# A change to a kernel

A Trainium2 kernel in raw Bass. Each change is traced through the code before it is run; then its result is given, and at the end why.

## The kernel

This version passes the check below. Parts that the changes do not touch are left out, as marked.

~~~python
from contextlib import ExitStack
import concourse.bass as bass
from concourse import mybir
ALU = mybir.AluOpType
ACT = mybir.ActivationFunctionType
AX_X = mybir.AxisListType.X
F32 = mybir.dt.float32
F32R = mybir.dt.float32r
BF16 = mybir.dt.bfloat16
I32 = mybir.dt.int32
U32 = mybir.dt.uint32
P = 128
class Chain:
    def __init__(self, eng, sem):
        self.eng, self.sem, self.n = eng, sem, 0
# ... lines 16 to 19 left out
class Region:
    def __init__(self, nc, start):
        self.nc, self.at = nc, -(-start // 32) * 32
    def __call__(self, name, shape, dt=F32):
        t = self.nc.alloc_sbuf_tensor_at(name, shape, dt, offset=self.at)
        size = mybir.dt.size(dt)
        for n in shape[1:]:
            size *= n
        self.at += -(-size // 32) * 32
        assert self.at <= self.nc.sbuf_usable_end, (name, self.at, self.nc.sbuf_usable_end)
        return t
def ds(start, size):
    return bass.ds(start, size)
def gps_layer(nc, x, src, dst, edge_weight, gnn_W, gnn_alpha, W_qkv, R_feat, W_out, b_out,
              gate_w, gate_b, w1, b1, w2, b2, out):
    N, D = x.shape
    E = src.shape[0]
    HD, FD = R_feat.shape
    NH = D // HD
    NE, _, HID = w1.shape
# ... lines 40 to 42 left out
    TP = 125
    T = N // TP
    KD = D // P
    NF = NH * FD
    assert T * TP == N and TOPK == 2
    GC, WIN = 5, 26
    GE = GC * P
    FULL = E // GE
    TAIL = E - FULL * GE
    KEYS = T * WIN
    RING = 2
    PSR = 3
    GPI = 6
    TURNS = -(-E // (GE * GPI))
# ... lines 57 to 63 stand in the diff
    ROWS = 2 * SB
    TRASH = NE * ROWS
    HT = HID // P
    CH = 4
# ... lines 68 to 71 left out
    assert SLOTS >= CAP and CH == KD and WR == NCH
    xg_rows = nc.dram_tensor("xg_rows", (TRASH + TOPK * N, D), F32, kind="Internal").ap()
    y_rows = nc.dram_tensor("y_rows", (NE * ROWS, D), F32, kind="Internal").ap()
    ctx = ExitStack()
    with ctx:
        def sem(name):
            return ctx.enter_context(nc.semaphore(name))
        bank = [ctx.enter_context(nc.psum_tensor(f"bank{i}", [P, 512], F32)) for i in range(8)]
        keep = Region(nc, nc.sbuf_base)
        X = keep("X", [TP, T + 1, D])
        ident = keep("ident", [P, P])
        ones_f = keep("ones_f", [P, 1])
        ones_b = keep("ones_b", [TP, TP], BF16)
        tri_b = keep("tri_b", [TP, TP], BF16)
        b1T = keep("b1T", [P, NE * HT])
        b2T = keep("b2T", [P, NE * KD])
# ... lines 88 to 106 stand in the diff
        iota_r = graph("iota_r", [P, P])
        iota_k = graph("iota_k", [P, KEYS])
        col_r = graph("col_r", [P, G, GC])
        col_key = graph("col_key", [P, G, GC])
        col_w = graph("col_w", [P, G, GC, 2])
        col_blk = graph("col_blk", [P, G, GC])
        col_dst = graph("col_dst", [P, G, GC])
        first_dst = graph("first_dst", [1, G], I32)
# ... lines 115 to 122 stand in the diff
        k_min = graph("k_min", [TP, NF])
# ... lines 124 to 144 stand in the diff
        row_w = first("row_w", [G, GE])
        valid = first("valid", [G, GE])
        src_f = first("src_f", [G, GE])
        dst_f = first("dst_f", [G, GE])
        blk_i = first("blk_i", [G, GE], I32)
        blk_f = first("blk_f", [G, GE])
        r_f = first("r_f", [G, GE])
        rel = first("rel", [G, GE])
        inside = first("inside", [G, GE])
        key_f = first("key_f", [G, GE])
        w_hi = first("w_hi", [G, GE], F32R)
        w_lo = first("w_lo", [G, GE])
        n_in = first("n_in", [G, 1])
        gw_row = first("gw_row", [NE, D])
        Rbd = first("Rbd", [P, 2 * FD])
        b1_row = first("b1_row", [NE * HT, P])
        b2_row = first("b2_row", [NE * KD, P])
# ... lines 162 to 182 stand in the diff
        pr = moe("pr", shp)
        cmp_gt = moe("cmp_gt", [TP, T * NE, NE])
        cmp_eq = moe("cmp_eq", [TP, T * NE, NE])
        lower_e = moe("lower_e", [TP, NE, NE])
        rank = moe("rank", flat)
        is_k = moe("is_k", [TP, TOPK, T * NE])
        routed = moe("routed", flat)
        wm = moe("wm", flat)
        bits = moe("bits", [TP, 3, NE], I32)
        thr = moe("thr", [TP, NE], I32)
        next_bits = moe("next_bits", [TP, 3, NE], I32)
        cand = moe("cand", [TP, 3, NE], I32)
        next_cand = moe("next_cand", [TP, 3, NE], I32)
        over = moe("over", [TP, 3, T * NE], BF16)
        n_over = moe("n_over", [TP, 3, NE])
        grown = moe("grown", [TP, 3, NE])
        more = moe("more", [TP, NE], I32)
        above = moe("above", flat, BF16)
        tied = moe("tied", flat, BF16)
        room = moe("room", [TP, 2, NE])
        fits = moe("fits", [TP, 2, T * NE])
        sel = moe("sel", flat, BF16)
        first_row = moe("first_row", flat)
        slot = moe("slot", [TP, 2, T * NE])
        p_sel = moe("p_sel", flat)
        trash = moe("trash", [TP, TOPK * T])
        pick = moe("pick", [TP, 3, TOPK, T * NE])
# ... lines 210 to 215 stand in the diff
        yT = em("yT", [P, KD, SLOTS])
        y_cross = em("y_cross", [P, KD, SLOTS])
        y = em("y", [SB, 2, D])
        hid = em("hid", [P, HT, 2 * SLOTS], F32R)
        pre = em("pre", [P, 4, SLOTS])
        gel = em("gel", [P, 4, SLOTS])
        cm = Region(nc, keep.at)
        got = cm("got", [TP, 4, TOPK, D])
        part = cm("part", [TP, 4, D])
        res = cm("res", [TP, 4, D])
        rows_zeroed = sem("rows_zeroed"); edges_in = sem("edges_in"); x_in = sem("x_in")
        qk_in = sem("qk_in"); r_in = sem("r_in"); g_in = sem("g_in"); v_in = sem("v_in")
        small_in = sem("small_in"); wo_in = sem("wo_in"); bo_in = sem("bo_in")
        ident_made = sem("ident_made"); consts_made = sem("consts_made"); A_step = sem("A_step")
        xg_zeroed = sem("xg_zeroed")
# ... lines 231 to 233 left out
        h_out = sem("h_out"); h_ready = sem("h_ready"); v_out = sem("v_out"); v_ready = sem("v_ready")
        k_out = sem("k_out"); kmin_ready = sem("kmin_ready"); kexp_ready = sem("kexp_ready")
        kf_ready = sem("kf_ready"); q_out = sem("q_out"); qmin_ready = sem("qmin_ready")
        qexp_ready = sem("qexp_ready"); qt_ready = sem("qt_ready"); kv_out = sem("kv_out")
        away_ready = sem("away_ready"); square_ready = sem("square_ready")
# ... lines 239 to 250 stand in the diff
        scattered = sem("scattered")
        raw_in = [sem(f"raw_in{i}") for i in range(WR)]
        w_hi_ready = sem("w_hi_ready"); w_lo_ready = sem("w_lo_ready"); w_end_hi = sem("w_end_hi"); w_end_ready = sem("w_end_ready"); piece_out = sem("piece_out")
        xg_in = sem("xg_in"); xgT_out = sem("xgT_out"); x_hi_ready = sem("x_hi_ready"); x_lo_ready = sem("x_lo_ready")
        hid_out = sem("hid_out"); pre_ready = sem("pre_ready"); hid_hi_ready = sem("hid_hi_ready")
        hid_lo_ready = sem("hid_lo_ready"); gelu_done = sem("gelu_done"); y_cross_ready = sem("y_cross_ready"); yT_ready = sem("yT_ready")
        y_out = sem("y_out"); y_ready = sem("y_ready"); y_stored = sem("y_stored")
# ... lines 258 to 264 stand in the diff
        S_SMALL = S_GT + KD
        N_SETUP = S_SMALL + 1
        block = ctx.enter_context(nc.Block())
        def bc(ap, shape):
            return ap.to_broadcast(shape)
        def row3(t):
            return t[:, :].rearrange("g (c p) -> g c p", c=GC)
        @block.sync
        def _(sp):
# ... lines 274 to 277 left out
            sp.dma_start(raw_qk[:], W_qkv[:, 0:2 * D].rearrange("(k p) n -> p k n", p=P)).then_inc(qk_in, 16)
# ... lines 279 to 281 left out
            for p in (slice(0, 112), slice(112, TP)):
                sp.dma_start(X[p, 0:T, :], x.rearrange("(t p) d -> p t d", p=TP)[p]).then_inc(x_in, 16)
            sp.dma_start(raw_g[:], gnn_W.rearrange("(k p) n -> p k n", p=P)).then_inc(g_in, 16)
            sp.dma_start(Wcat[:, :, D:2 * D], W_qkv[:, 2 * D:3 * D].rearrange("(k p) n -> p k n", p=P)).then_inc(v_in, 16)
            sp.dma_start(Wo[:], W_out.rearrange("(k p) n -> p k n", p=P)).then_inc(wo_in, 16)
            sp.dma_start(bo_all[:], b_out.partition_broadcast(TP)).then_inc(bo_in, 16)
            sp.dma_start(xg_rows[0:TRASH, :].rearrange("(b p) d -> p b d", p=SB),
                         bc(zero_rows[:, :].unsqueeze(1), [SB, TRASH // SB, D])).then_inc(xg_zeroed, 16)
            sp.wait_ge(x2_ready, T)
# ... lines 291 to 296 left out
            def load_xg(e):
                sp.dma_start(xg[:], xg_rows[ds(e * ROWS, ROWS), :].rearrange("(c p) d -> p c d", p=SB)).then_inc(xg_in, 16)
            def store_y(e):
                sp.wait_ge(y_ready, 2 * e + 4)
                sp.dma_start(y_rows[ds(e * ROWS, ROWS), :].rearrange("(c p) d -> p c d", p=SB), y[:]).then_inc(y_stored, 16)
# ... lines 302 to 316 left out
            sp.wait_ge(xg_zeroed, 16)
# ... lines 318 to 333 left out
        def _(pool):
# ... lines 335 to 338 left out
            g.memset(ident[:], 0.0).then_inc(ident_made, 1)
# ... lines 340 to 361 left out
            g.memset(A[:], 0.0).then_inc(A_step, 1)
            def distances(gi, s):
                g.tensor_tensor(away[:, s], bc(iota_k[:, :].unsqueeze(1), [P, GC, KEYS]),
                                bc(col_key[:, ds(gi, 1), :].rearrange("p a c -> p (a c)").unsqueeze(2), [P, GC, KEYS]),
                                ALU.subtract).then_inc(away_ready, 1)
            pool.wait_ge(act_setup, S_MAP)
            for s in range(RING):
                distances(s, s)
            with pool.Fori(1, G // RING) as n:
                for s in range(RING):
                    pool.wait_ge(key_ready, n * RING + (s + 1 - RING))
                    distances(n * RING + s, s)
            pool.wait_ge(x2_ready, T)
            g.memset(lower_e[:], 1.0).then_inc(route_consts, 1)
            pool.wait_ge(route_consts, 1)
            g.affine_select(out=lower_e[:], in_=lower_e[:], compare_op=ALU.is_gt, fill=0.0, base=0,
                            pattern=[[1, NE], [-1, NE]], channel_multiplier=0).then_inc(route_consts, 1)
            g.iota(first_row[:], [[0, T], [ROWS, NE]], base=0, channel_multiplier=0, allow_small_or_imprecise_dtypes=True)
# ... lines 380 to 385 stand in the diff
                    g.indirect_dma_start(out=xg_rows, out_offset=bass.IndirectOffsetOnAxis(ap=scat_idx[:, k * T + t:k * T + t + 1], axis=0),
                                         in_=xn2[:, t, :], in_offset=None).then_inc(scattered, 16)
            with pool.Fori(0, NE * NP // WR) as n:
                for c in range(WR):
                    pool.wait_ge(w_hi_ready, (n * WR + c) * (CH - 1) + 1)
                    g.tensor_tensor(parts[:, c, 0, CH - 1, :], raw[:, c, CH - 1, :], bc(zero_c[:, 0:1], [P, 512]), ALU.add).then_inc(w_end_hi, 1)
                    pool.wait_ge(w_hi_ready, (n * WR + c) * (CH - 1) + (CH - 1))
                    g.tensor_tensor(parts[:, c, 1, CH - 2, :], raw[:, c, CH - 2, :], parts[:, c, 0, CH - 2, :].bitcast(F32), ALU.subtract)
                    pool.wait_ge(w_end_hi, n * WR + (c + 1))
                    g.tensor_tensor(parts[:, c, 1, CH - 1, :], raw[:, c, CH - 1, :], parts[:, c, 0, CH - 1, :].bitcast(F32),
                                    ALU.subtract).then_inc(w_end_ready, 1)
# ... lines 397 to 405 left out
        def _(pe):
            mm, tr = nc.tensor.matmul, nc.tensor.transpose
# ... lines 408 to 419 left out
            pe.wait_ge(edge_step, EDGE_STEPS)
# ... lines 421 to 428 left out
            mm(ps[0:1, 128:129], n_in[:], ones_f[0:G, :], start=True, stop=True).then_inc(pe_setup, 1)
# ... lines 430 to 454 left out
            PT, PA, PB, PKV, PKS = bank[3], bank[4], bank[5], bank[6], bank[7]
# ... lines 456 to 461 left out
            def group(gi, s):
                pe.wait_ge(src_ready, gi + 1)
                pe.wait_ge(key_ready, gi + 1)
                products(bank[s % PSR], s % RING).then_inc(grp_out, 1)
            def tile_work(i, first):
                G_ = lambda s: group(i * GPI + s, s)
                pe.wait_ge(xn_ready, i + 1)
                for k in range(KD):
                    last = tr(PT[:, k * TP:(k + 1) * TP], xn[:, k * P:(k + 1) * P], ident[0:TP, 0:TP])
# ... lines 471 to 473 left out
                def project(ps, cols, ks):
                    for k in ks:
                        last = mm(ps, xnT[:, k, :], Wcat[:, k, cols], start=(k == 0), stop=(k == KD - 1))
                    return last
                project(PA[0:TP, :], slice(0, D), (0, 1))
                G_(1)
                project(PA[0:TP, :], slice(0, D), (2, 3)).then_inc(h_out, 1)
                project(PB[0:TP, :], slice(D, 2 * D), (0,))
                G_(2)
# ... lines 483 to 489 stand in the diff
                for m in range(2):
                    for k in range(KD):
                        last = mm(PB[:, m * TP:(m + 1) * TP], Mq[:, k, m * P:(m + 1) * P], xnT[:, k, :],
# ... lines 493 to 496 left out
                for m in range(2):
                    mm(PKV[:, m * 256:(m + 1) * 256], Kf[:, m * P:(m + 1) * P], V[:, m * 256:(m + 1) * 256],
                       start=(first and m == 0), stop=False, skip_group_check=True)
                    last = mm(PKS[:, m:m + 1], Kf[:, m * P:(m + 1) * P], ones_f[0:TP, :],
                              start=(first and m == 0), stop=False, skip_group_check=True)
# ... lines 502 to 504 left out
            with pe.Fori(1, T) as i:
                tile_work(i, False)
            with pe.Fori(T, TURNS) as i:
                for s in range(GPI):
                    group(i * GPI + s, s)
            some = pe.value_load(flag[0:1, 0:1], min_val=0, max_val=G * GE)
            with pe.If(some):
                pe.nop().then_inc(gen_out, 1)
# ... lines 513 to 554 stand in the diff
                mm(bank[0][0:TP, 0:3 * T * NE], ones_b[:], over[:, :, :].rearrange("p j f -> p (j f)"),
                   start=True, stop=True).then_inc(over_out, 1)
            def ranks(ps, mask):
                mm(ps[0:TP, 0:T * NE], tri_b[:], mask[:], start=True, stop=False, skip_group_check=True)
                for s in range(1, T):
                    last = mm(ps[0:TP, s * NE:T * NE], ones_b[:], mask[:, 0:(T - s) * NE], start=False,
# ... lines 561 to 563 left out
            mm(bank[1][0:TP, 0:T * NE], ones_b[:], above[:], start=True, stop=True).then_inc(rank_out, 1)
            ranks(bank[2], tied)
            pe.wait_ge(mask_ready, 3)
            ranks(bank[3], sel)
            PH, PX, PO = (bank[0], bank[1], bank[4]), (bank[2], bank[3]), (*bank[5:8], bank[4])
# ... lines 569 to 627 left out
        def _(act):
            av = nc.scalar.activation
# ... lines 630 to 632 left out
            act.dma_start(gate_b_all[:], gate_b.partition_broadcast(TP)).then_inc(small_in, 16)
# ... lines 634 to 637 left out
            def square(gi, s):
                act.wait_ge(away_ready, gi + 1)
                av(away[:, s % RING], away[:, s % RING], ACT.Square).then_inc(square_ready, 1)
            def one_hot(gi, s, free=None):
# ... lines 642 to 644 left out
                av(key1h[:, s % RING], away[:, s % RING], ACT.Relu, bias=1.0, scale=-1.0).then_inc(key_ready, 1)
            for s in range(2 * KD):
                ps = take(S_QKT + s)
                av(qkT[:, s, :], ps[:], ACT.Copy).then_inc(act_setup, 1)
            for k, col in enumerate((col_r[:], col_key[:], col_w[:, :, :, 0], col_w[:, :, :, 1], col_blk[:], col_dst[:])):
                ps = take(S_EDGE + k)
                av(col, ps[:, 0:GC * G].rearrange("p (c g) -> p g c", c=GC), ACT.Copy).then_inc(act_setup, 1)
            ps = take(S_EDGE + 6)
            av(first_dst[:], ps[0:1, 0:G], ACT.Copy)
            av(flag[:], ps[0:1, 128:129], ACT.Relu, bias=float(G * GE), scale=-1.0).then_inc(act_setup, 1)
            for s in range(4):
                ps = take(S_MAP + s)
                half = slice((s % 2) * 2, (s % 2) * 2 + 2)
                to = Mq[:, half, :] if s < 2 else Wcat[:, half, 2 * D:]
                av(to, ps[:].rearrange("p (d n) -> p d n", d=2), ACT.Copy).then_inc(act_setup, 1)
                if s < RING:
                    square(s, s)
                elif s == RING:
# ... lines 663 to 669 stand in the diff
                av(Wcat[:, s, 0:D], ps[:], ACT.Copy).then_inc(act_setup, 1)
            ps = take(S_SMALL)
            av(b1T[:], ps[:, 0:NE * HT], ACT.Copy)
            av(b2T[:], ps[:, 128:128 + NE * KD], ACT.Copy)
            av(gwT[:, :, :], ps[:, 160:160 + KD * NE].rearrange("p (k e) -> p k e", k=KD), ACT.Copy).then_inc(act_setup, 1)
            PT, PA, PB, PKV, PKS = bank[3], bank[4], bank[5], bank[6], bank[7]
# ... lines 676 to 681 left out
            with act.Fori(0, T) as i:
                act.wait_ge(xnT_out, i + 1)
                av(xnT[:], PT[:, 0:KD * TP].rearrange("p (k t) -> p k t", k=KD), ACT.Copy).then_inc(xnT_ready, 1)
# ... lines 685 to 691 stand in the diff
                av(V[:], PB[0:TP, :], ACT.Copy).then_inc(v_ready, 1)
                act.wait_ge(kmin_ready, i + 1)
                av(k_exp[:], k_min[:], ACT.Exp).then_inc(kexp_ready, 1)
                ahead(i, 4)
                act.wait_ge(qmin_ready, i + 1)
                av(q_exp[:], q_min[:], ACT.Exp).then_inc(qexp_ready, 1)
# ... lines 698 to 700 left out
            act.wait_ge(kv_out, T)
            for m in range(2):
                for h in range(4):
                    p = slice(h * FD, (h + 1) * FD)
# ... lines 705 to 725 stand in the diff
            def split_hi(e, c, j):
                if j == CH - 1:
                    return
                if j == 0:
# ... lines 730 to 734 left out
                av(parts[:, c % WR, 0, j, :], raw[:, c % WR, j, :], ACT.Copy).then_inc(w_hi_ready, 1)
            def x_hi(e):
                for h in range(2):
                    act.wait_ge(xgT_out, e * 2 + (h + 1))
                    av(xgT[:, 2 * h:2 * h + 2, 0:SLOTS], PX[h][:, 0:2 * SLOTS].rearrange("p (k c) -> p k c", k=2), ACT.Copy).then_inc(x_hi_ready, 1)
            def cross_y(e):
                act.wait_ge(piece_out, e * NCH + 2 * NCH)
                for d in range(KD):
                    av(y_cross[:, d, :], PO[d][:, SLOTS:2 * SLOTS], ACT.Identity, bias=b2T[:, ds(e * KD + d, 1)]).then_inc(y_cross_ready, 1)
            def take_y(e):
                act.wait_ge(y_out, e * 2 + 1)
                act.wait_ge(y_stored, (e + 1) * 16)
                av(y[:, 0, :], PX[0][0:SB, :], ACT.Copy).then_inc(y_ready, 1)
            def expert(e, first, last_one):
                if not first:
                    cross_y(e - 1)
                for c in range(NP):
                    for j in range(CH):
# ... lines 753 to 755 left out
                        if c < NCH and j % 2 == 1:
# ... lines 757 to 762 left out
                            av(hid[:, q - 1:q + 1, 0:SLOTS], gel[:, two, :], ACT.Copy).then_inc(hid_hi_ready, 1)
# ... lines 764 to 782 left out
        def _(dve):
# ... lines 784 to 814 left out
            PT, PA, PB = bank[3], bank[4], bank[5]
            def wait_apart(sem, value):
                dve.wait_ge(sem, value)
                dve.sem_inc(waited_apart, 1)
            def sources(gi, slot):
                for j in range(GC):
                    last = v.scalar_tensor_tensor(
# ... lines 822 to 825 left out
                        op0=ALU.is_equal, op1=ALU.mult)
                return last
            def add_group(gi, s):
                at = dve.value_load(first_dst[0:1, ds(gi, 1)], min_val=0, max_val=N - 1)
                dve.wait_ge(grp_out, gi + 2)
                dve.wait_ge(A_step, gi + 1)
                win = A[:, :, ds(at, WIN)]
                v.tensor_tensor(win, win, bank[s % PSR][0:TP, 0:KEYS].rearrange("p (b w) -> p b w", b=T), ALU.add).then_inc(A_step, 1)
            dve.wait_ge(act_setup, S_MAP)
            dve.wait_ge(edge_step, EDGE_STEPS)
            def norm_tile(i):
                v.tensor_scalar(xn[:], X[:, ds(i, 1), :].rearrange("p a d -> p (a d)"), mv[:, ds(i, 1), 0], rstd[:, ds(i, 1)],
                                ALU.subtract, ALU.mult).then_inc(xn_ready, 1)
            norm_tile(0)
            sources(0, 0).then_inc(src_ready, 1)
            dve.wait_ge(small_in, 80)
            ln(v.tensor_scalar(alpha_neg[:], alpha_neg[:], -1.0, None, ALU.mult))
            with dve.Fori(0, T) as i:
                for s in range(GPI):
                    if s == 5:
                        dve.wait_ge(kexp_ready, i + 1)
# ... lines 847 to 852 stand in the diff
                    if s == 5:
                        dve.wait_ge(q_out, i + 1)
                        v.tensor_scalar(q_min[:], PB[:, 0:2 * TP], 0.0, None, ALU.min).then_inc(qmin_ready, 1)
                        norm_tile(i + 1)
                        dve.wait_ge(qexp_ready, i + 1)
                        v.scalar_tensor_tensor(out=QT[:, :, ds(i * TP, TP)], in0=PB[:, 0:2 * TP].rearrange("p (m t) -> p m t", m=2),
                                               scalar=0.0, in1=q_exp[:].rearrange("p (m t) -> p m t", m=2),
                                               op0=ALU.max, op1=ALU.add).then_inc(qt_ready, 1)
                    add_group(i * GPI + s, s)
            for s in range(GPI):
                if s + 1 < GPI:
                    sources((TURNS - 1) * GPI + s + 1, (s + 1) % RING).then_inc(src_ready, 1)
# ... lines 865 to 867 left out
            with dve.If(some):
                v.memset(A[:], 0.0)
                v.memset(win_lo[:], -float(WIN)).then_inc(gen_w, 1)
                with dve.Fori(0, NWIN) as w:
                    dve.wait_ge(gen_w, w + 1)
                    v.tensor_scalar(win_lo[:], win_lo[:], float(WIN), None, ALU.add).then_inc(gen_w, 1)
                    wait_apart(gen_w, w + 2)
                    with dve.Fori(0, G) as gi:
                        n = w * G + gi
                        k = [0]
                        def link(ins):
                            k[0] += 1
                            ins.then_inc(gen_step, 1)
                            dve.wait_ge(gen_step, n * GEN_STEPS + k[0])
                        dcol = col_dst[:, ds(gi, 1), :].rearrange("p a c -> p (a c)")
                        bcol = col_blk[:, ds(gi, 1), :].rearrange("p a c -> p (a c)")
                        link(v.tensor_scalar(gen_rel[:], dcol, win_lo[:, 0:1], None, ALU.subtract))
                        link(v.tensor_scalar(gen_in[:], gen_rel[:], 0.0, None, ALU.is_ge))
                        link(v.scalar_tensor_tensor(out=gen_in[:], in0=gen_rel[:], scalar=float(WIN), in1=gen_in[:], op0=ALU.is_lt, op1=ALU.mult))
                        link(v.scalar_tensor_tensor(out=gen_key[:], in0=bcol, scalar=float(WIN), in1=gen_rel[:], op0=ALU.mult, op1=ALU.add))
                        link(v.scalar_tensor_tensor(out=gen_key[:], in0=gen_key[:], scalar=1.0, in1=gen_in[:], op0=ALU.add, op1=ALU.mult))
                        link(v.tensor_scalar(gen_key[:], gen_key[:], -1.0, None, ALU.add))
                        dve.wait_ge(gen_out, n + 1)
                        sources(gi, 0)
                        v.tensor_tensor(key1h[:, 0], bc(iota_k[:, :].unsqueeze(1), [P, GC, KEYS]),
                                        bc(gen_key[:, :].unsqueeze(2), [P, GC, KEYS]), ALU.is_equal).then_inc(gen_step, 1)
                        dve.wait_ge(gen_out, n + 2)
                        win = A[:, :, ds(w * WIN, WIN)]
# ... lines 896 to 904 stand in the diff
                dve.wait_ge(zrec_step, t * 2 + 1)
                v.reciprocal(zrec[:, 1, :], zrec[:, 0, :]).then_inc(zrec_step, 1)
# ... lines 907 to 939 stand in the diff
            dve.wait_ge(exp_ready, 1)
            st(v.tensor_reduce(sm[:, 0, :], ex[:], AX_X, ALU.add))
            st(v.reciprocal(sm[:, 1, :], sm[:, 0, :]))
            st(v.tensor_tensor(pr[:], ex[:], bc(sm[:, 1, :].unsqueeze(2), shp), ALU.mult))
            prf = pr[:, :, :].rearrange("p t e -> p (t e)")
            others = bc(pr[:, :, :].unsqueeze(2), [TP, T, NE, NE])
            mine = bc(pr[:, :, :].unsqueeze(3), [TP, T, NE, NE])
            c4 = lambda m: m[:, :, :].rearrange("p (t e) f -> p t e f", e=NE)
            v.tensor_tensor(c4(cmp_gt), others, mine, ALU.is_gt)
            st(v.tensor_tensor(c4(cmp_eq), others, mine, ALU.is_equal))
            dve.wait_ge(route_consts, 3)
            st(v.tensor_tensor(c4(cmp_eq), c4(cmp_eq), bc(lower_e[:, :, :].unsqueeze(1), [TP, T, NE, NE]), ALU.mult))
            st(v.tensor_tensor(cmp_gt[:], cmp_gt[:], cmp_eq[:], ALU.add))
# ... lines 953 to 965 left out
            with dve.Fori(0, ROUNDS // ROUNDS_TURN) as n:
                for r in range(ROUNDS_TURN):
                    k = [0]
                    def link(ins, wait=True):
                        k[0] += 1
                        ins.then_inc(srch_step, 1)
                        if wait:
                            dve.wait_ge(srch_step, n * (SRCH * ROUNDS_TURN) + (SRCH * r + k[0]))
                    v.tensor_tensor(over[:, :, :].rearrange("p j (t e) -> p j t e", e=NE), bc(tv(wm[:, :]).unsqueeze(1), [TP, 3, T, NE]),
                                    bc(cand[:, :, :].bitcast(F32).unsqueeze(2), [TP, 3, T, NE]), ALU.is_ge).then_inc(over_ready, 1)
# ... lines 976 to 978 left out
                    link(v.tensor_tensor(next_cand[:], next_bits[:], bc(thr[:, :].unsqueeze(1), [TP, 3, NE]), ALU.bitwise_or), wait=False)
                    dve.wait_ge(over_out, n * ROUNDS_TURN + (r + 1))
# ... lines 981 to 988 left out
            v.tensor_tensor(tv(above[:, :]), tv(wm[:, :]), thr_b, ALU.is_gt).then_inc(mask_ready, 1)
            v.tensor_tensor(tv(tied[:, :]), tv(wm[:, :]), thr_b, ALU.is_equal).then_inc(mask_ready, 1)
# ... lines 991 to 996 left out
            v.tensor_tensor(sel[:], fits[:, 1, :], above[:], ALU.add).then_inc(mask_ready, 1)
# ... lines 998 to 1015 left out
            PH, PX, PO = (bank[0], bank[1], bank[4]), (bank[2], bank[3]), (*bank[5:8], bank[4])
# ... lines 1017 to 1022 left out
            def x_lo(e):
                for h in range(2):
                    dve.wait_ge(x_hi_ready, e * 2 + (h + 1))
                    k = slice(2 * h, 2 * h + 2)
                    v.tensor_tensor(xgT[:, k, SLOTS:], PX[h][:, 0:2 * SLOTS].rearrange("p (k c) -> p k c", k=2),
                                    xgT[:, k, 0:SLOTS].bitcast(F32), ALU.subtract).then_inc(x_lo_ready, 1)
            def hid_lo(e, q):
                dve.wait_ge(hid_hi_ready, e * (HT // 2) + (q // 2 + 1))
                v.tensor_tensor(hid[:, q:q + 2, SLOTS:], gel[:, q % 4:q % 4 + 2, :], hid[:, q:q + 2, 0:SLOTS].bitcast(F32),
                                ALU.subtract).then_inc(hid_lo_ready, 1)
# ... lines 1033 to 1038 left out
            def take_y(e):
                dve.wait_ge(y_out, e * 2 + 2)
                dve.wait_ge(y_stored, (e + 1) * 16)
                v.tensor_copy(y[0:SLOTS - SB, 1, :], PX[1][0:SLOTS - SB, :]).then_inc(y_ready, 1)
            def expert(e, first, last_one):
                if not first:
                    add_y(e - 1)
                for c in range(NP):
                    for j in range(CH):
                        q = CH * c + j
                        if c < NCH:
                            dve.wait_ge(hid_out, e * HT + (q + 1))
                            v.tensor_reduce(pre[:, q % 4, :], PH[q % 3][:, 0:2 * SLOTS].rearrange("p (a s) -> p s a", a=2),
                                            AX_X, ALU.add).then_inc(pre_ready, 1)
# ... lines 1053 to 1073 left out
            for t in range(T):
# ... lines 1075 to 1077 left out
                v.scalar_tensor_tensor(out=part[:, t % 4, :], in0=got[:, t % 4, 0, :], scalar=comb_w[:, t:t + 1], in1=X[:, t, :],
                                       op0=ALU.mult, op1=ALU.add).then_inc(part_ready, 1)
                dve.wait_ge(part_ready, t + 1)
                v.scalar_tensor_tensor(out=res[:, t % 4, :], in0=got[:, t % 4, 1, :], scalar=comb_w[:, T + t:T + t + 1],
                                       in1=part[:, t % 4, :], op0=ALU.mult, op1=ALU.add).then_inc(res_ready, 1)
# ... lines 1083 to 1106 left out
~~~

## The check

Each version is built for the chip and then run in the instruction-level simulator with its race detector on. The run must end, and the outputs must be finite and agree with the reference within bounds. A version can fail by a data race, a semaphore race, a deadlock, NaN or inf, wrong values, a read of memory that it has not written, or a refusal by the build. The simulator fills memory that was never written with NaN and refuses most reads of bytes that still belong to an earlier tile. The race detector takes semaphore waits and drains, with what follows from them, as order. Queue order serves between TensorE's matmuls and transposes, except in the row-tile case below; on another engine it does not order a compute instruction's write after an earlier compute instruction's read, whatever the distance. It also counts as data races, when nothing orders them, two engines on one PSUM bank and 32-partition quadrant, reads included; two matmuls from different row tiles of one tiling mode into one bank and quadrant; and two Pool instructions in which different Q7 cores both read or both write the same 16 partitions, the cores being counted from each operand's start partition. A wait on an engine's compute instruction covers its earlier compute instructions. Most reads of SBUF or PSUM bytes last written under another tensor's name are refused, padding included.

## Change 1, to the kernel above

~~~diff
--- before.py
+++ after.py
@@ -57,7 +57,7 @@
     G = TURNS * GPI
     assert GPI % RING == 0 and GPI % PSR == 0 and TURNS == T + 1 and 0 < TAIL and FULL < G
     NWIN = -(-N // WIN)
-    AW = NWIN * WIN + WIN
+    AW = max(NWIN * WIN, N + WIN)
     SLOTS = 188
     SB = 96
     BLOCKS = (slice(0, SB), slice(SB, SLOTS))
@@ -88,19 +88,21 @@
         gwT = keep("gwT", [P, KD, NE])
         gate_b_all = keep("gate_b_all", [TP, NE])
         stats = keep("stats", [TP, T, 6])
+        sd2 = keep("sd2", [TP, 1])
+        rstd2 = keep("rstd2", [TP, 1])
         mv = keep("mv", [TP, T + 1, 2])
         sd = keep("sd", [TP, T])
         rstd = keep("rstd", [TP, T + 1])
         zero_c = keep("zero_c", [P, 1])
-        exp_eps = keep("exp_eps", [TP, 1])
+        lg = keep("lg", [TP, T, NE])
         eps_c = keep("eps_c", [TP, 1])
         scat_idx = keep("scat_idx", [TP, TOPK * T], U32)
         gath_idx = keep("gath_idx", [TP, TOPK * T], U32)
         comb_w = keep("comb_w", [TP, TOPK * T])
         graph = Region(nc, keep.at)
         A = graph("A", [TP, T, AW])
-        Wcat = graph("Wcat", [P, KD, 2 * D + NF])
         Mq = graph("Mq", [P, KD, NF])
+        Wo_lo = Region(nc, graph.at)("Wo_lo", [P, KD, D], F32R)
         Wo = graph("Wo", [P, KD, D])
         alpha_neg = graph("alpha_neg", [TP, 1])
         bo_all = graph("bo_all", [TP, D])
@@ -115,8 +117,9 @@
         flag = graph("flag", [1, 1], I32)
         KV = graph("KV", [P, 2, 260])
         shared = graph.at
-        H = graph("H", [TP, T, D])
+        H_hi = graph("H_hi", [TP, T, D], F32R)
         QT = graph("QT", [P, 2, N])
+        Wo_hi = Region(nc, graph.at)("Wo_hi", [P, KD, D], F32R)
         xnT = graph("xnT", [P, KD, TP])
         V = graph("V", [TP, D])
         Kf = graph("Kf", [TP, NF])
@@ -124,21 +127,26 @@
         k_exp = graph("k_exp", [TP, NF])
         q_min = graph("q_min", [P, 2 * TP])
         q_exp = graph("q_exp", [P, 2 * TP])
-        late = max(graph.at, shared + 4 * (KD * 2 * D * 2 + KD * D))
-        graph = Region(nc, late)
+        graph = Region(nc, max(graph.at, shared + 4 * (KD * 2 * D * 2 + KD * D)))
+        wcat_at = graph.at
+        Wcat = graph("Wcat", [P, KD, 2 * D + NF])
+        late = graph.at
+        gen = Region(nc, graph.at)
+        win_lo = gen("win_lo", [P, 1])
+        gen_rel = gen("gen_rel", [P, GC])
+        gen_in = gen("gen_in", [P, GC])
+        gen_key = gen("gen_key", [P, GC])
         xn = graph("xn", [TP, D])
         src_w = graph("src_w", [P, RING, GC, 2 * P], F32R)
         key1h = graph("key1h", [P, RING, GC, KEYS], F32R)
-        away = graph("away", [P, RING, GC, KEYS])
-        win_lo = graph("win_lo", [P, 1])
-        gen_rel = graph("gen_rel", [P, GC])
-        gen_in = graph("gen_in", [P, GC])
-        gen_key = graph("gen_key", [P, GC])
+        away = graph("away", [P, RING, GC, KEYS], BF16)
+        h_lo_at = graph.at
+        H_lo = graph("H_lo", [TP, T, D], F32R)
         first = Region(nc, shared)
         raw_qk = first("raw_qk", [P, KD, 2 * D])
         qkT = first("qkT", [P, 2 * KD, D])
         raw_g = first("raw_g", [P, KD, D])
-        assert first.at <= late
+        assert first.at <= wcat_at
         first = Region(nc, late)
         row_src = first("row_src", [G, GE], I32)
         row_dst = first("row_dst", [G, GE], I32)
@@ -162,21 +170,21 @@
         zero_rows = first("zero_rows", [SB, D])
         second = Region(nc, late)
         Qt = second("Qt", [P, 2, TP])
-        At = second("At", [TP, T, TP])
+        At = second("At", [TP, 2, T, TP], F32R)
         zn = second("zn", [TP, D])
         zrec = second("zrec", [TP, 2, NH])
-        znT = second("znT", [P, KD, TP])
+        znT = second("znT", [P, 2, KD, TP], F32R)
         agg_pos = second("agg_pos", [TP, D])
         agg_neg = second("agg_neg", [TP, D])
+        xn2_t = second("xn2_t", [TP, D])
+        xn2T = second("xn2T", [P, KD, TP])
+        assert second.at <= h_lo_at
         moe = Region(nc, keep.at)
         raw = moe("raw", [P, WR, CH, 512])
         parts = moe("parts", [P, WR, 2, CH, 512], F32R)
         over_ = moe.at
-        xn2 = moe("xn2", [TP, T, D])
-        xn2T = moe("xn2T", [P, 2, KD, TP])
         shp = [TP, T, NE]
         flat = [TP, T * NE]
-        lg = moe("lg", shp)
         mx = moe("mx", [TP, T])
         ex = moe("ex", shp)
         sm = moe("sm", [TP, 2, T])
@@ -210,6 +218,9 @@
         sel_k = moe("sel_k", [TP, 2, TOPK * T])
         slot_k = moe("slot_k", [TP, TOPK * T])
         scat_f = moe("scat_f", [TP, 2, TOPK * T])
+        assert moe.at <= wcat_at
+        rows2 = Region(nc, wcat_at)
+        xn2 = rows2("xn2", [TP, T, D])
         em = Region(nc, over_)
         xg = em("xg", [SB, 2, D])
         xgT = em("xgT", [P, KD, 2 * SLOTS], F32R)
@@ -239,12 +250,14 @@
         key_ready = sem("key_ready"); src_ready = sem("src_ready"); grp_out = sem("grp_out")
         gen_step = sem("gen_step"); gen_w = sem("gen_w"); waited_apart = sem("waited_apart"); gen_out = sem("gen_out"); A_final = sem("A_final")
         kv_ready = sem("kv_ready")
-        qt_c = sem("qt_c"); at_c = sem("at_c"); z_out = sem("z_out"); zrec_step = sem("zrec_step")
-        zn_ready = sem("zn_ready"); znT_out = sem("znT_out"); znT_ready = sem("znT_ready")
+        wo_hi_ready = sem("wo_hi_ready"); wo_ready = sem("wo_ready"); h_lo_ready = sem("h_lo_ready")
+        qt_c = sem("qt_c"); at_hi_ready = sem("at_hi_ready"); at_lo_ready = sem("at_lo_ready"); z_out = sem("z_out")
+        zrec_step = sem("zrec_step"); zn_ready = sem("zn_ready"); znT_out = sem("znT_out")
+        znT_hi_ready = sem("znT_hi_ready"); znT_ready = sem("znT_ready")
         agg_out = sem("agg_out"); agg_parts = sem("agg_parts"); mix_out = sem("mix_out"); x2_step = sem("x2_step")
         x2_ready = sem("x2_ready")
-        ln2_step = sem("ln2_step"); std2_done = sem("std2_done"); xn2_ready = sem("xn2_ready")
-        xn2T_out = sem("xn2T_out"); xn2T_ready = sem("xn2T_ready"); gate_out = sem("gate_out")
+        std2_done = sem("std2_done"); rstd2_ready = sem("rstd2_ready"); xn2_ready = sem("xn2_ready"); xn2_kept = sem("xn2_kept")
+        xn2T_out = sem("xn2T_out"); xn2T_ready = sem("xn2T_ready"); gate_out = sem("gate_out"); lg_ready = sem("lg_ready")
         route_consts = sem("route_consts"); route_step = sem("route_step"); exp_ready = sem("exp_ready")
         over_ready = sem("over_ready"); over_out = sem("over_out"); srch_step = sem("srch_step")
         mask_ready = sem("mask_ready"); rank_out = sem("rank_out"); idx_ready = sem("idx_ready")
@@ -258,7 +271,7 @@
         got_in = [sem(f"got_in{i}") for i in range(4)]
         part_ready = sem("part_ready"); res_ready = sem("res_ready")
         stored = [sem(f"stored{i}") for i in range(4)]
-        EDGE_STEPS, EXP_AT, GEN_STEPS, SRCH, ROUNDS, ROUNDS_TURN = 8, 3, 8, 8, 15, 5
+        EDGE_STEPS, EXP_AT, GEN_STEPS, SRCH, ROUNDS, ROUNDS_TURN = 8, 2, 8, 8, 15, 5
         S_QKT, S_EDGE = 0, 2 * KD
         S_MAP = S_EDGE + 7
         S_GT = S_MAP + 4
@@ -380,6 +393,7 @@
             g.iota(trash[:], [[N, TOPK], [TP, T]], base=TRASH, channel_multiplier=1,
                    allow_small_or_imprecise_dtypes=True).then_inc(route_consts, 1)
             pool.wait_ge(idx_ready, 1)
+            pool.wait_ge(xn2_kept, T)
             pool.wait_ge(xg_zeroed, 16)
             for t in range(T):
                 for k in range(TOPK):
@@ -483,7 +497,7 @@
                 project(PB[0:TP, :], slice(D, 2 * D), (1, 2))
                 G_(3)
                 project(PB[0:TP, :], slice(D, 2 * D), (3,)).then_inc(v_out, 1)
-                pe.wait_ge(h_ready, i + 1)
+                pe.wait_ge(h_lo_ready, i + 1)
                 project(PA[0:TP, 0:NF], slice(2 * D, 2 * D + NF), range(KD)).then_inc(k_out, 1)
                 G_(4)
                 pe.wait_ge(v_ready, i + 1)
@@ -513,42 +527,58 @@
                 with pe.Fori(0, NWIN * G) as n:
                     pe.wait_ge(gen_step, n * GEN_STEPS + 7)
                     products(bank[0], 0).then_inc(gen_out, 1)
-            PZ, PN, PG, PM = bank[4], bank[5], bank[0], bank[1]
-            pe.wait_ge(kv_ready, 1)
-            pe.wait_ge(A_final, 1)
-            pe.wait_ge(wo_in, 16)
-            with pe.Fori(0, T) as t:
+            PZ, PN, PG, PM, PX, PL = bank[4], bank[5], bank[0], bank[1], bank[2], bank[7]
+            SPLIT = ((0, 0), (0, 1), (1, 0))
+            def gate(t):
+                for k in range(KD):
+                    last = mm(PL[0:TP, 0:NE], xn2T[:, k, :], gwT[:, k, :], start=(k == 0), stop=(k == KD - 1))
+                last.then_inc(gate_out, 1)
+            def turn_xn2(t):
+                pe.wait_ge(xn2_ready, t + 1)
+                for k in range(KD):
+                    last = tr(PX[:, k * TP:(k + 1) * TP], xn2_t[:, k * P:(k + 1) * P], ident[0:TP, 0:TP])
+                last.then_inc(xn2T_out, 1)
+            def mix_tile(t, first):
                 pe.wait_ge(qt_c, t + 1)
                 for m in range(2):
                     mm(PZ[0:TP, m * 256:(m + 1) * 256], Qt[:, m, :], KV[:, m, 0:256], start=True, stop=True)
                     last = mm(PN[0:TP, m * 4:(m + 1) * 4], Qt[:, m, :], KV[:, m, 256:260], start=True, stop=True)
                 last.then_inc(z_out, 1)
-                pe.wait_ge(at_c, t + 1)
-                for b in range(T):
-                    last = mm(PG[0:TP, :], At[:, b, :], H[:, b, :], start=(b == 0), stop=(b == T - 1))
-                last.then_inc(agg_out, 1)
-                pe.wait_ge(zn_ready, t + 1)
+                if not first:
+                    pe.wait_ge(agg_parts, t)
+                for half in range(2):
+                    pe.wait_ge(at_lo_ready, t * 2 + (half + 1))
+                    for b in range(half * T // 2, (half + 1) * T // 2):
+                        for n, (a, h) in enumerate(SPLIT):
+                            last = mm(PG[0:TP, :], At[:, a, b, :], (H_hi, H_lo)[h][:, b, :], start=(b == 0 and n == 0),
+                                      stop=(b == T - 1 and n == 2))
+                    last.then_inc(agg_out, 1)
+                    if half == 0:
+                        pe.wait_ge(zn_ready, t + 1)
+                        for k in range(KD):
+                            last = tr(PT[:, k * TP:(k + 1) * TP], zn[:, k * P:(k + 1) * P], ident[0:TP, 0:TP])
+                        last.then_inc(znT_out, 1)
+                        if not first:
+                            turn_xn2(t - 1)
+                if not first:
+                    pe.wait_ge(xn2T_ready, t)
+                    gate(t - 1)
+                pe.wait_ge(znT_ready, t + 1)
+                if first:
+                    pe.wait_ge(wo_ready, 1)
                 for k in range(KD):
-                    last = tr(PT[:, k * TP:(k + 1) * TP], zn[:, k * P:(k + 1) * P], ident[0:TP, 0:TP])
-                last.then_inc(znT_out, 1)
-                pe.wait_ge(znT_ready, t + 1)
-                for k in range(KD):
-                    last = mm(PM[0:TP, :], znT[:, k, :], Wo[:, k, :], start=(k == 0), stop=(k == KD - 1))
+                    for n, (a, w) in enumerate(SPLIT):
+                        last = mm(PM[0:TP, :], znT[:, a, k, :], (Wo_hi, Wo_lo)[w][:, k, :], start=(k == 0 and n == 0),
+                                  stop=(k == KD - 1 and n == 2))
                 last.then_inc(mix_out, 1)
-            PL = bank[7]
-            pe.wait_ge(x2_ready, T)
-            for i in range(T // 2):
-                for u in range(2):
-                    pe.wait_ge(xn2_ready, 2 * i + u + 1)
-                    for k in range(KD):
-                        last = tr(bank[3 + u][:, k * TP:(k + 1) * TP], xn2[:, 2 * i + u, k * P:(k + 1) * P], ident[0:TP, 0:TP])
-                    last.then_inc(xn2T_out, 1)
-                for u in range(2):
-                    t = 2 * i + u
-                    pe.wait_ge(xn2T_ready, t + 1)
-                    for k in range(KD):
-                        last = mm(PL[0:TP, t * NE:(t + 1) * NE], xn2T[:, u, k, :], gwT[:, k, :], start=(k == 0), stop=(k == KD - 1))
-                    last.then_inc(gate_out, 1)
+            pe.wait_ge(kv_ready, 1)
+            pe.wait_ge(A_final, 1)
+            mix_tile(0, True)
+            with pe.Fori(1, T) as t:
+                mix_tile(t, False)
+            turn_xn2(T - 1)
+            pe.wait_ge(xn2T_ready, T)
+            gate(T - 1)
             pe.wait_ge(consts_made, 4)
             with pe.Fori(0, ROUNDS) as n:
                 pe.wait_ge(over_ready, n + 1)
@@ -663,7 +693,7 @@
                     act.wait_ge(ln_step, 2)
                     act.wait_ge(consts_made, 3)
                     av(sd[:], mv[:, 0:T, 1], ACT.Sqrt, bias=eps_c[:]).then_inc(std_done, 1)
-                    av(exp_eps[:], eps_c[:], ACT.Exp)
+                    av(sd2[:], eps_c[:], ACT.Exp)
             one_hot(0, 0)
             for s in range(KD):
                 ps = take(S_GT + s)
@@ -685,7 +715,7 @@
                 ahead(i, 0)
                 ahead(i, 1)
                 act.wait_ge(h_out, i + 1)
-                av(H[:, ds(i, 1), :].rearrange("p a d -> p (a d)"), PA[0:TP, :], ACT.Copy).then_inc(h_ready, 1)
+                av(H_hi[:, ds(i, 1), :].rearrange("p a d -> p (a d)"), PA[0:TP, :], ACT.Copy).then_inc(h_ready, 1)
                 ahead(i, 2)
                 ahead(i, 3)
                 act.wait_ge(v_out, i + 1)
@@ -705,21 +735,50 @@
                     av(KV[p, m, h * HD:(h + 1) * HD], PKV[p, m * 256 + h * HD:m * 256 + (h + 1) * HD], ACT.Copy)
                     last = av(KV[p, m, 256 + h:257 + h], PKS[p, m:m + 1], ACT.Copy)
             last.then_inc(kv_ready, 1)
-            PG = bank[0]
+            PG, PX = bank[0], bank[2]
+            act.wait_ge(wo_in, 16)
+            act.wait_ge(qt_ready, T)
+            av(Wo_hi[:], Wo[:], ACT.Copy).then_inc(wo_hi_ready, 1)
             act.wait_ge(A_final, 1)
-            act.wait_ge(qt_ready, T)
-            with act.Fori(0, T) as t:
-                av(Qt[:], QT[:, :, ds(t * TP, TP)], ACT.Copy).then_inc(qt_c, 1)
-                av(At[:], A[:, :, ds(t * TP, TP)], ACT.Copy).then_inc(at_c, 1)
+            def at_hi(t, half):
+                tiles = slice(half * T // 2, (half + 1) * T // 2)
+                av(At[:, 0, tiles, :], A[:, tiles, ds(t * TP, TP)], ACT.Copy).then_inc(at_hi_ready, 1)
+            def std2(t):
+                act.wait_ge(x2_ready, t + 1)
+                av(sd2[:], stats[:, 1, 1:2], ACT.Sqrt, bias=eps_c[:]).then_inc(std2_done, 1)
+            def take_xn2(t):
+                act.wait_ge(xn2_ready, t + 1)
+                av(xn2[:, ds(t, 1), :].rearrange("p a d -> p (a d)"), xn2_t[:], ACT.Copy).then_inc(xn2_kept, 1)
+                act.wait_ge(xn2T_out, t + 1)
+                av(xn2T[:], PX[:, 0:KD * TP].rearrange("p (k t) -> p k t", k=KD), ACT.Copy).then_inc(xn2T_ready, 1)
+            def mix_tile(t, first, last_one):
+                if not first:
+                    std2(t - 1)
                 act.wait_ge(znT_out, t + 1)
-                av(znT[:], PT[:, 0:KD * TP].rearrange("p (k t) -> p k t", k=KD), ACT.Copy).then_inc(znT_ready, 1)
+                av(znT[:, 0], PT[:, 0:KD * TP].rearrange("p (k t) -> p k t", k=KD), ACT.Copy).then_inc(znT_hi_ready, 1)
+                if not last_one:
+                    act.wait_ge(agg_out, t * 2 + 1)
+                    at_hi(t + 1, 0)
+                if not first:
+                    take_xn2(t - 1)
+                if not last_one:
+                    act.wait_ge(z_out, t + 1)
+                    av(Qt[:], QT[:, :, ds((t + 1) * TP, TP)], ACT.Copy).then_inc(qt_c, 1)
+                act.wait_ge(agg_out, t * 2 + 2)
+                if not last_one:
+                    at_hi(t + 1, 1)
                 av(agg_pos[:], PG[0:TP, :], ACT.Relu)
                 av(agg_neg[:], PG[0:TP, :], ACT.Relu, scale=-1.0).then_inc(agg_parts, 1)
-            act.wait_ge(x2_ready, T)
-            av(sd[:], mv[:, 0:T, 1], ACT.Sqrt, bias=eps_c[:]).then_inc(std2_done, 1)
-            for t in range(T):
-                act.wait_ge(xn2T_out, t + 1)
-                av(xn2T[:, t % 2], bank[3 + t % 2][:, 0:KD * TP].rearrange("p (k t) -> p k t", k=KD), ACT.Copy).then_inc(xn2T_ready, 1)
+            av(Qt[:], QT[:, :, 0:TP], ACT.Copy).then_inc(qt_c, 1)
+            at_hi(0, 0)
+            at_hi(0, 1)
+            av(sd2[:], eps_c[:], ACT.Sqrt)
+            mix_tile(0, True, False)
+            with act.Fori(1, T - 1) as t:
+                mix_tile(t, False, False)
+            mix_tile(T - 1, False, True)
+            std2(T - 1)
+            take_xn2(T - 1)
             act.wait_ge(route_step, EXP_AT)
             av(ex[:], lg[:], ACT.Exp).then_inc(exp_ready, 1)
             PH, PX, PO = (bank[0], bank[1], bank[4]), (bank[2], bank[3]), (*bank[5:8], bank[4])
@@ -847,6 +906,11 @@
                         v.scalar_tensor_tensor(out=Kf[:], in0=PA[0:TP, 0:NF], scalar=0.0, in1=k_exp[:],
                                                op0=ALU.max, op1=ALU.add).then_inc(kf_ready, 1)
                     sources(i * GPI + (s + 1), (s + 1) % RING).then_inc(src_ready, 1)
+                    if s == 2:
+                        dve.wait_ge(h_ready, i + 1)
+                        at_i = (slice(None), ds(i, 1), slice(None))
+                        v.tensor_tensor(H_lo[at_i].rearrange("p a d -> p (a d)"), PA[0:TP, :],
+                                        H_hi[at_i].rearrange("p a d -> p (a d)").bitcast(F32), ALU.subtract).then_inc(h_lo_ready, 1)
                     if s == 4:
                         dve.wait_ge(k_out, i + 1)
                         v.tensor_scalar(k_min[:], PA[0:TP, 0:NF], 0.0, None, ALU.min).then_inc(kmin_ready, 1)
@@ -896,9 +960,25 @@
                         v.tensor_tensor(win, win, bank[0][0:TP, 0:KEYS].rearrange("p (b w) -> p b w", b=T), ALU.add).then_inc(gen_step, 1)
                         dve.wait_ge(gen_step, n * GEN_STEPS + 8)
             v.nop().then_inc(A_final, 1)
-            PZ, PN, PM = bank[4], bank[5], bank[1]
-            dve.wait_ge(kv_ready, 1)
-            with dve.Fori(0, T) as t:
+            PZ, PN, PM, PL = bank[4], bank[5], bank[1], bank[7]
+            dve.wait_ge(wo_hi_ready, 1)
+            v.tensor_tensor(Wo_lo[:], Wo[:], Wo_hi[:].bitcast(F32), ALU.subtract).then_inc(wo_ready, 1)
+            dve.wait_ge(bo_in, 16)
+            def at_lo(t, half):
+                dve.wait_ge(at_hi_ready, t * 2 + (half + 1))
+                tiles = slice(half * T // 2, (half + 1) * T // 2)
+                v.tensor_tensor(At[:, 1, tiles, :], A[:, tiles, ds(t * TP, TP)], At[:, 0, tiles, :].bitcast(F32),
+                                ALU.subtract).then_inc(at_lo_ready, 1)
+            def norm2(t):
+                dve.wait_ge(std2_done, t + 1)
+                v.reciprocal(rstd2[:], sd2[:]).then_inc(rstd2_ready, 1)
+                dve.wait_ge(rstd2_ready, t + 1)
+                v.tensor_scalar(xn2_t[:], X[:, ds(t, 1), :].rearrange("p a d -> p (a d)"), stats[:, 1, 0:1], rstd2[:],
+                                ALU.subtract, ALU.mult).then_inc(xn2_ready, 1)
+            def logits(t):
+                dve.wait_ge(gate_out, t + 1)
+                v.tensor_tensor(lg[:, ds(t, 1), :].rearrange("p a e -> p (a e)"), PL[0:TP, 0:NE], gate_b_all[:], ALU.add).then_inc(lg_ready, 1)
+            def mix_tile(t, first, last_one):
                 xt = X[:, ds(t, 1), :].rearrange("p a d -> p (a d)")
                 dve.wait_ge(z_out, t + 1)
                 v.tensor_scalar(zrec[:, 0, :], PN[0:TP, 0:NH], 1e-6, None, ALU.add).then_inc(zrec_step, 1)
@@ -907,33 +987,41 @@
                 dve.wait_ge(zrec_step, t * 2 + 2)
                 v.tensor_tensor(zn[:, :].rearrange("p (h f) -> p h f", h=NH), PZ[0:TP, :].rearrange("p (h f) -> p h f", h=NH),
                                 bc(zrec[:, 1, :].unsqueeze(2), [TP, NH, HD]), ALU.mult).then_inc(zn_ready, 1)
+                if not first:
+                    norm2(t - 1)
+                v.tensor_tensor(xt, xt, bo_all[:], ALU.add).then_inc(x2_step, 1)
+                dve.wait_ge(znT_hi_ready, t + 1)
+                v.tensor_tensor(znT[:, 1], PT[:, 0:KD * TP].rearrange("p (k t) -> p k t", k=KD), znT[:, 0].bitcast(F32),
+                                ALU.subtract).then_inc(znT_ready, 1)
+                if not last_one:
+                    at_lo(t + 1, 0)
+                    at_lo(t + 1, 1)
+                if not first:
+                    logits(t - 1)
                 dve.wait_ge(agg_parts, t + 1)
+                dve.wait_ge(x2_step, t * 5 + 1)
                 v.scalar_tensor_tensor(out=xt, in0=agg_neg[:], scalar=alpha_neg[:, 0:1], in1=xt, op0=ALU.mult, op1=ALU.add).then_inc(x2_step, 1)
-                dve.wait_ge(x2_step, t * 6 + 1)
+                dve.wait_ge(x2_step, t * 5 + 2)
                 v.tensor_tensor(xt, xt, agg_pos[:], ALU.add).then_inc(x2_step, 1)
-                dve.wait_ge(x2_step, t * 6 + 2)
-                dve.wait_ge(bo_in, 16)
-                v.tensor_tensor(xt, xt, bo_all[:], ALU.add).then_inc(x2_step, 1)
-                dve.wait_ge(x2_step, t * 6 + 3)
+                dve.wait_ge(x2_step, t * 5 + 3)
                 dve.wait_ge(mix_out, t + 1)
                 v.tensor_tensor(xt, xt, PM[0:TP, :], ALU.add).then_inc(x2_step, 1)
-                wait_apart(x2_step, t * 6 + 4)
+                wait_apart(x2_step, t * 5 + 4)
                 v.bn_stats(stats[:, 0, :], xt).then_inc(x2_step, 1)
-                wait_apart(x2_step, t * 6 + 5)
-                v.bn_aggr(stats[:, 1, 0:2], stats[:, 0, :]).then_inc(x2_step, 1)
-                dve.wait_ge(x2_step, t * 6 + 6)
-                v.tensor_copy(mv[:, ds(t, 1), :].rearrange("p a s -> p (a s)"), stats[:, 1, 0:2]).then_inc(x2_ready, 1)
-            dve.wait_ge(std2_done, 1)
-            v.reciprocal(rstd[:, 0:T], sd[:]).then_inc(ln2_step, 1)
-            dve.wait_ge(ln2_step, 1)
-            for t in range(T):
-                v.tensor_scalar(xn2[:, t, :], X[:, t, :], mv[:, t, 0:1], rstd[:, t:t + 1], ALU.subtract, ALU.mult).then_inc(xn2_ready, 1)
+                wait_apart(x2_step, t * 5 + 5)
+                v.bn_aggr(stats[:, 1, 0:2], stats[:, 0, :]).then_inc(x2_ready, 1)
+            at_lo(0, 0)
+            at_lo(0, 1)
+            mix_tile(0, True, False)
+            with dve.Fori(1, T - 1) as t:
+                mix_tile(t, False, False)
+            mix_tile(T - 1, False, True)
+            norm2(T - 1)
+            logits(T - 1)
             st = Chain(dve, route_step)
-            PL = bank[7]
             def tv(ap):
                 return ap.rearrange("p (t e) -> p t e", e=NE)
-            dve.wait_ge(gate_out, T)
-            st(v.tensor_tensor(lg[:], tv(PL[0:TP, 0:T * NE]), bc(gate_b_all[:, :].unsqueeze(1), shp), ALU.add))
+            dve.wait_ge(lg_ready, T)
             st(v.tensor_reduce(mx[:], lg[:], AX_X, ALU.max))
             st(v.tensor_tensor(lg[:], lg[:], bc(mx[:, :].unsqueeze(2), shp), ALU.subtract))
             assert st.n == EXP_AT
~~~

### Trace

1. Hunks in order.
 - AW becomes `max(NWIN * WIN, N + WIN)`.
 - `keep` gains `sd2`, `rstd2` and `lg`, and loses `exp_eps`.
 - `Wcat` moves behind `shared`. `Wo_lo` shares bytes with `Wo`; `H` becomes `H_hi` (F32R).
 - `Wo_hi` overlays `xnT`, `V`, `Kf` and their neighbours.
 - `gen` tensors overlay `xn`; `away` becomes BF16; `H_lo` is placed after `away`. `first`, `second` and `graph` all start from `late`.
 - `At` and `znT` are doubled; `xn2_t` and `xn2T` join `second`; `xn2` sits at `wcat_at`.
 - Semaphores are renamed or added; EXP_AT goes from 3 to 2; Pool gains a wait on `xn2_kept`.
 - PE, ACT and DVE mix loops become split products, with norm2 and gate run one tile behind, in banks 0, 1, 2, 3, 4, 5 and 7.

2. Shapes. `PA[0:TP, :]` receives D columns of one bank and the k range is 0 to 3, so D = 512 and KD = 4. `h * FD` with four heads fills 128 partitions, so FD = 32, NF = 256, HD = 64 and NH = 8. TP = 125. T is not printed. `SLOTS = 188`, b2T columns 128 to 160 (NE = 8) and the single-bank `3 * T * NE` fit N = 1000, T = 8, which is used below as an inference. Then TURNS = 9, G = 54, KEYS = 208, GE = 640.

3. AW. NWIN = 39, so AW = max(1014, 1026) = 1026. `add_group` reads up to 999 + 26 = 1025 columns, and the general path ends at 1014. Both fit.

4. `Wo_lo` on `Wo`: does the in-place subtraction destroy an input another reader needs? ACT copies `Wo` into `Wo_hi` first, and DVE runs `dve.wait_ge(wo_hi_ready, 1)` before subtracting. Each element is written at its own input address, and PE reads only the new name after `wo_ready`. Closed.

5. `Wo_hi` spans 8192 bytes. `xnT` 2016, `V` 2048, `Kf`, `k_min`, `k_exp` and `q_min` 1024 each make 8160, so it ends in `q_exp`. Before writing, ACT waits `kv_out` T (PE has read `V`, `Kf`) and `qt_ready` T (DVE has read `q_exp`, after `q_out`). Closed.

6. `H_lo` timing. `h_ready` follows the ACT copy of PA; DVE then reads PA and increments `h_lo_ready`; PE reuses PA only after `pe.wait_ge(h_lo_ready, i + 1)`. ACT and DVE reads of PA are ordered by `h_ready`, so bank 4 is safe. PE at that wait has already issued G_(3), whose `src_ready` increment for s = 3 comes from the DVE s = 2 turn before the H_lo block, so there is no cycle.

7. `H_lo` location: which `first` bytes does it overlay, and are their readers finished? Offsets from `late`: xn 2048, src_w 2*5*256*4 = 10240, key1h 2*5*208*4 = 8320, away in BF16 4160. `H_lo` begins at 24768 and has 8*512*4 = 16384 bytes, ending at 41152.

8. `first` also begins at `late`. The fourteen [G, GE] tensors `row_src` through `w_lo` take 14*2560 = 35840. `n_in` 32 gives 35872, `gw_row` 2048 gives 37920, `Rbd` 256 gives 38176, and `b1_row` and `b2_row` 512 each give 39200. `zero_rows` [SB, D] follows, 39200 to 41248. `H_lo` tile 7 covers 24768 + 7*2048 = 39104 to 41152, so it overlaps `zero_rows` by 1952 bytes on partitions 0 to 95. The old graph tail ended near 29000, so this overlap is new.

9. Who reads `zero_rows`? SP issues `bc(zero_rows[:, :].unsqueeze(1), ...)` into `xg_rows` with `.then_inc(xg_zeroed, 16)`, after the x, gnn_W, V, Wo and bias loads. The printed waits on `xg_zeroed` are Pool's after `idx_ready` and SP's later one. Both come long after the i = 7 trip of the DVE Fori.

10. Does anything else order that DMA read before the `H_lo[7]` write? The DVE chain is `h_ready` 8 from ACT, `h_out` 8 from PE, `xn_ready`, then setup loads; none counts `xg_zeroed`. The `bo_in` wait, even had it come earlier, belongs to a previous DMA. The Trainium skill's DMA page says only the full completion increment shows a DMA finished, and same-queue placement gives no such order. `gw_row` and `b2_row` are safe, since PE read them in setup before `h_out`; `zero_rows` has no PE reader. Some DVE setup lines are left out, but the layout before the change gave them no printed reason to wait on this DMA. An unordered DMA read and DVE write therefore meets the race rule.

11. Mix schedule. At first trip, ACT posts Qt and At hi halves 1 and 2; DVE posts lo 1 and 2; PE posts z_out 1 and, after half 0, agg_out 1 and znT_out 1. ACT copies znT hi, then waits agg_out 1 before at_hi(1, 0); DVE at_lo(1, 0) waits at_hi_ready 3. For half 1, PE needs at_lo_ready 2, already there. agg_out 2 frees at_hi(1, 1), and agg_parts 1 follows. The middle trip t = 3 has PE waiting agg_parts 3 before PG, at_lo_ready 7 and 8, and xn2T_ready 3; ACT's std2(2) needs x2_ready 3, which DVE posts in trip 2. The last trip skips the lookahead on both ACT and DVE. No cycle appears.

12. x2_step has five increments: bias, neg, pos, PM, bn_stats; the waits use t*5 + 1 to + 5. They agree. EXP_AT = 2 matches reduce plus subtract. `lg` and `stats` are in `keep`, safe from `raw` loads after `x2_ready` T.

13. `mix_out` protects PM and `gate_out` protects PL: PE's next gate follows `xn2T_ready`, ACT's take after xn2_ready of the next tile, issued by DVE after logits of the previous one. `xn2` takes 16384 of Wcat's 20480 bytes, and Pool waits `xn2_kept` T before scattering. `assert moe.at <= wcat_at` depends on WR, whose value is left out; it cannot be totalled.

14. Weighing: the fault is the `H_lo` write of the last tile over `zero_rows` while the zeroing DMA may still read it; it depends on T = 8 or more and on no unseen wait. The assert over WR is the main other way to fail, and would come at the build. The forecast is a data race on SBUF.

Verdict before the run: it fails with a data race (chance of passing: 22 in 100).

### Result

The version failed with a data race.

~~~text
RaceCondition: Single-core race (core 0)
WRITE(H_lo_105) without proper synchronization with prior op READ(zero_rows_128) that updates xg_zeroed to 16, but this WRITE only waited on xg_zeroed >= 0. The prior op is SDMA packets on HWDGE queue of SP (qSPDynamicHW) engines 0,1,2,3,4,5,6,7,8,9,10,11,12,13,14,15 (#15 on engine 0).
Prior Instruction I-205 :  SP DMACopy out=[dt.float32@xg_rows_set:[[512, 96], [49152, 16], [1, 512]]] in=[dt.float32@zero_rows_128_set:[[512, 96], [0, 16], [1, 512]]] queue=qSPDynamicHW mode=Copy oob_is_err=True cce_op=AluOpType.bypass single_packet=False ant_dge_precooked=True  update:S[xg_zeroed]+=16
Current Instruction I-3438 : DVE TensorTensor out=[dt.float32r@H_lo_105_set:R[DVE_tmp_3445][[5120, 125], [1, 512]]] in=[dt.float32@bank4_set:[[512, 125], [1, 512]], dt.float32@H_hi_86_set:R[DVE_tmp_3443][[5120, 125], [1, 512]]] op=AluOpType.subtract  update:S[h_lo_ready]++1
~~~

## Trying a fix

Steps 8 to 10 found this: DVE's WRITE(H_lo_105) counts only xg_zeroed >= 0 against SP's READ(zero_rows_128). The pitch 5120 makes T = 10, so tiles 5 and 6 overlap. DVE must wait for xg_zeroed 16 before its loop; no address then moves.

~~~diff
--- before.py
+++ after.py
@@ -899,4 +899,5 @@
             sources(0, 0).then_inc(src_ready, 1)
             dve.wait_ge(small_in, 80)
+            dve.wait_ge(xg_zeroed, 16)
             ln(v.tensor_scalar(alpha_neg[:], alpha_neg[:], -1.0, None, ALU.mult))
             with dve.Fori(0, T) as i:
~~~

The full count of 16 shows that the zeroing DMA has finished before any H_lo tile is written. A deadlock would need SP to wait, before that DMA, on work of the DVE loop; no printed line does so, and the left-out SP lines likely wait on setup only. The mix loops never finished in the failed run, so a hidden race there, or rounding from the split products, is the larger risk. Chance of passing: 81 in 100.

The patched version passed the check.

The run confirms that no other printed or left-out fault stops this check; the patched version was not run on a chip. The patch cures the fault and gives up the overlap of the zeroing DMA with DVE's first five trips, whose tiles do not touch `zero_rows`. "DVE must wait for xg_zeroed 16 before its loop" is too strong: the write of tile 5 is the first to need it. The forecast's left-out SP lines were a guess; the run ended without deadlock.

## Why change 1 failed

The deciding rule is that of the Trainium skill's DMA page: only the full completion count shows that a DMA is done. Before the change the graph tail ended at 33216 bytes from `late`, below `zero_rows` at 39200, so placement alone kept the graph tensors off that read. On a chip a late DMA could copy `H_lo` values into rows meant to be zero; whether timing brings the two together, or those rows reach an output, was not run.

The trace in hindsight. The first forecast, a data race on SBUF, was right. Steps 8 to 10 decided it: the overlap, then no wait on `xg_zeroed`.

Step 2's inferred "T = 8" is false: T is 10, so N is 1250, TURNS 11, G 66 and KEYS 260. Step 3's "NWIN = 39, so AW = max(1014, 1026) = 1026" should be 49 and max(1274, 1276) = 1276; its "999 + 26 = 1025" is 1249 + 26 = 1275, and its general path ends at 1274, not 1014 (both still fit).

Step 7's key1h of 8320 is 10400, its away of 4160 is 5200 (5216 with padding) and its 16384 bytes are 20480, so its "begins at 24768" is 27904 and its end is 48384. Step 8's "`H_lo` tile 7 covers" is false: tile 5 (38144 to 40192) and tile 6 (40192 to 42240) together cover all 2048 bytes of `zero_rows`, not 1952 of them; its "near 29000" is 33216. What step 9 says of the i = 7 trip holds, but the trips that matter are i = 5 and i = 6. Step 10's "`H_lo[7]`" is the wrong tile for the same reason; for tiles 5 and 6 its counts of `h_ready` and `h_out` are 6 and 7. Step 13's "16384 of Wcat's 20480" is 20480 of 20480. Step 14's "last tile" is false likewise.

Step 10 allowed for left-out setup lines; the failing run settles that none of them ordered this DMA. Step 13's unseen WR assert did not refuse the build. The patched version ran through the mix loops, where step 11 found no cycle.

To carry over. When a buffer is added, enlarged or moved over a setup region, add up both layouts and list the accesses to the old tensors that may still be running there. An engine that writes the new buffer needs an ordered path from each such DMA, which its full completion count gives, and from each such access by another engine or by its own earlier compute instructions.
